# A change to a kernel

A Trainium2 kernel in raw Bass. Each change is traced through the code before it is run; then its result is given, and at the end why.

## The inputs

The reference program's inputs, by name, type and shape:

~~~text
x: float32 [16, 128, 256]
ctx_1024: float32 [16, 128, 256]
L0_attn_Wk: float32 [256, 256]
L0_attn_Wv: float32 [256, 256]
L0_attn_Wo: float32 [256, 256]
L0_attn_freqs: float32 [256]
L0_ffn_router_w: float32 [8, 256]
L0_ffn_up_proj: float32 [8, 256, 512]
L0_ffn_down_proj: float32 [8, 256, 256]
~~~

## The kernel

This version passes the check below. Parts that the changes do not touch are left out, as marked.

~~~python
from contextlib import ExitStack
import numpy as np
import concourse.bass as bass
from concourse import mybir
ALU = mybir.AluOpType
ACT = mybir.ActivationFunctionType
AX_X = mybir.AxisListType.X
F32 = mybir.dt.float32
F32R = mybir.dt.float32r
F16 = mybir.dt.float16
I32 = mybir.dt.int32
P = 128
B, T, D = 16, 128, 256
KC = D // P
PAIRS = B // 2
E, DH = 8, 256
TOPK = 2
N = B * T
TILES = (N * TOPK + E * (P - 1)) // P
EPS = 1e-5
GAMMA = 0.96875
MASKED = 1e30
SKIP = 4 * N
ROUND = 12582912.0
TWO_PI = 2.0 * np.pi
TURN_HI = 6.28125
TURN_MID = float(np.float32(np.round((TWO_PI - TURN_HI) * 2.0 ** 21) / 2.0 ** 21))
TURN_LO = float(np.float32(TWO_PI - TURN_HI - TURN_MID))
SIN_MAX = 3.1415925
DVE_ROWS, POOL_ROWS, ACT_ROWS = range(0, 13), range(13, 20), range(20, TOPK * B)
C_DECAY, C_TRI, C_IDENT, C_ONE, C_ROW = 0, P, 2 * P, 3 * P, 3 * P + 1
C_PREF = C_ROW + P
C_CODE = C_PREF + E
C_END = C_CODE + TOPK * B
H_STRICT, H_ONES, H_ROW, H_CODE = 0, P, 2 * P, 3 * P
H_END = H_CODE + TOPK * B
W_UP, W_DOWN = 0, KC * 2 * DH
W_END = W_DOWN + KC * D
LATE = 4
FILL = ((0, 3, 2, 0, 0), (7, 4, 3, 5, 0), (15, 0, 0, 0, 3))
RING = 3
ROW = D + TOPK
HELD = 8
BY_DVE = 6
HALF = 63.5
# ... lines 46 to 65 left out
def decoder_block(nc, x, xT, ctxt, ctxT, wvT, woT, freq, routerT, weights, consts, halves, out):
    with ExitStack() as scope:
        def sb(name, shape, dt=F32):
            return scope.enter_context(nc.sbuf_tensor(name, shape, dt))
        def ps(name, shape, dt=F32):
            return scope.enter_context(nc.psum_tensor(name, shape, dt))
        def sem(name):
            return scope.enter_context(nc.semaphore(name))
        const = sb("const", [P, C_END])
        wv = sb("wv", [P, KC, D])
# ... lines 76 to 79 left out
        angle = sb("angle", [P, 2, D])
        turns = sb("turns", [P, 2, D])
        rem = sb("rem", [P, 2, D])
# ... lines 83 to 92 left out
        def part_of_space(words, dt=F32):
            taken[0] += words
            return space[:, taken[0] - words:taken[0]].bitcast(dt)
# ... lines 96 to 99 left out
        turned = work[:, 3, :, :].rearrange("p q (h d) -> p q h d", h=2)
        back = sb("back", [P, 2, 2, D])
        got = part_of_space(2 * KC * T).rearrange("p (q k t) -> p q k t", q=2, k=KC)
        st1 = sb("st1", [P, 2, 6])
# ... lines 104 to 119 left out
        logits = sb("logits", [P, B, E])
        eps = sb("eps", [P, 1])
        unused = sb("unused", [P, 1])
        w_hi = sb("w_hi", [P, E, W_END], F32R)
        w_lo = sb("w_lo", [P, E, W_END], F32R)
# ... lines 125 to 140 left out
        ties = sb("ties", [P, B, E])
        key = sb("key", [P, B, E])
        kmax = sb("kmax", [P, B])
        pick = sb("pick", [P, TOPK, B, E])
# ... lines 145 to 160 left out
        row_neg = sb("row_neg", [P, TOPK * B])
        off = back[:].rearrange("p q h d -> p (q h d)").bitcast(F16)[:, 0:len(ACT_ROWS) * P].rearrange(
            "p (n r) -> p n r", r=P)
        row_hot = part_of_space(TOPK * B * P // 2, F16).rearrange("p (n r) -> p n r", r=P)
# ... lines 165 to 170 left out
        padding = sb("padding", [P, TILES])
        past = angle[:].rearrange("p h d -> p (h d)")[:, 0:TILES * E].rearrange("p (t e) -> p t e", e=E)
        expert = sb("expert", [P, TILES])
        gather_idx = sb("gather_idx", [P, TILES], I32)
        scatter_idx = sb("scatter_idx", [P, TILES], I32)
        expert_idx = sb("expert_idx", [P, TILES], I32)
        xs_hi, xs_lo, hid_hi, hid_lo = ([parts[:, RING * n + s, :, :] for s in range(RING)] for n in range(4))
        silu, hid = cs[:, 0, :], cs[:, 1, :]
        x2_dram = nc.dram_tensor("x2_dram", (N, ROW), F32, kind="Internal").ap()
        y_dram = nc.dram_tensor("y_dram", (TOPK * N, D), F32, kind="Internal").ap()
        x2_pairs = x2_dram.rearrange("(j t q) d -> j t q d", q=2, t=T)[:, :, :, 0:D]
        gate_rows = x2_dram.rearrange("(j t q) d -> t j q d", q=2, t=T)[:, :, :, D:ROW]
        y_pairs = y_dram.rearrange("(j t n) d -> j t (n d)", t=T, n=2 * TOPK)
        p_v = ps("p_v", [P, 2, D])
        p_c = ps("p_c", [P, 2, 2, D])
        p_y = ps("p_y", [P, 2, D])
        p_t = ps("p_t", [P, 2, KC, T])
        p_s = ps("p_s", [P, 2 * D])
        p_a = ps("p_a", [P, 2, D])
        p_r = ps("p_r", [P, 2 * D])
        r1, r2 = p_y, p_a
        scores = p_s[:, 0:2 * T].rearrange("p (q s) -> p q s", q=2)
        rowsum = p_r[:, 0:2]
        plog = p_r[:, 64:64 + 2 * E].rearrange("p (q e) -> p q e", q=2)
        p_idle = [p_v[:, 0, 0:P], p_c[:, 0, 0, 0:P]]
        p_place = p_v[:].rearrange("p q d -> p (q d)")[:, 0:(B + 1) * E].rearrange("p (b e) -> p b e", e=E)
        p_inv = p_y[:].rearrange("p q d -> p (q d)")[:, 0:TILES]
        p_up = [p_v[:], p_c[:, 0, :, :], p_c[:, 1, :, :]]
        p_xt = p_y[:].rearrange("p q d -> p (q d)")[:, 0:D].rearrange("p (k t) -> p k t", k=KC)
        p_ht = p_t[:, 0, :, :]
        p_down = [p_s[:, 0:D], p_a[:, 0, :], p_r[:, 0:D]]
        rs3_again = p_a[:, 1, 0:2 * PAIRS].rearrange("p (j q) -> p j q", q=2)
        tri = const[:, C_TRI:C_TRI + P]
        ident = const[:, C_IDENT:C_IDENT + P]
        decay = const[:, C_DECAY:C_DECAY + P].rearrange("p (a s) -> p a s", a=1).to_broadcast([P, 2, T])
        const_in, half_in, wv_in, proj_in, freq_in = (sem(n) for n in (
            "const_in", "half_in", "wv_in", "proj_in", "freq_in"))
        carried = sem("carried")
        w_ok = [sem(f"w_ok{s}") for s in range(2)]
        hi_ok, lo_ok = sem("hi_ok"), sem("lo_ok")
        gate_ok, row_no_ok, row_hot2_ok = sem("gate_ok"), sem("row_no_ok"), sem("row_hot2_ok")
        off_ok, row_hot3_ok = sem("off_ok"), sem("row_hot3_ok")
        route, shift_ok, exp_ok, chosen_ok, place_ok = (sem(n) for n in (
            "route", "shift_ok", "exp_ok", "chosen_ok", "place_ok"))
        row_hot_ok, tile_hot_ok, inv_ok, index_ok, x2_saved = (sem(n) for n in (
            "row_hot_ok", "tile_hot_ok", "inv_ok", "index_ok", "x2_saved"))
        xs_ok = [sem(f"xs_ok{s}") for s in range(HELD)]
# ... lines 218 to 233 left out
        wvhi_ok, wvlo_ok, xThi_ok, xTlo_ok = (sem(n) for n in ("wvhi_ok", "wvlo_ok", "xThi_ok", "xTlo_ok"))
        angle_ok, sine_ok, cosine_ok, rotor_ok = (sem(n) for n in ("angle_ok", "sine_ok", "cosine_ok", "rotor_ok"))
        eps_ok = sem("eps_ok")
        clear_ok = sem("clear_ok")
        v_ok, turned_ok, sums_ok, back_ok, got_ok, y_ok = (sem(n) for n in (
# ... lines 239 to 248 left out
        def pipeline(engine, step, first=-1):
            def fixed(i):
                step(i, i % 2, lambda k: 0 <= i + k < PAIRS)
            for i in range(first, 2):
                fixed(i)
            with engine.Fori(1, PAIRS // 2 - 1) as half:
                step(2 * half, 0, lambda k: True)
                step(2 * half + 1, 1, lambda k: True)
            for i in range(PAIRS - 2, PAIRS + 2):
                fixed(i)
        def tile_pipeline(step):
            def fixed(k):
                step(k, lambda d: ((k + d) % RING, (k + d) // RING), lambda d: 0 <= k + d < TILES)
            for k in range(-1, TILES + 2):
                fixed(k)
        block = scope.enter_context(nc.Block())
        @block.sync
        def _(sp):
            def flat(v):
                names = "abcd"[:len(v.shape) - 1]
                return v.rearrange(f"p {' '.join(names)} -> p ({' '.join(names)})")
            def load(tile, src, ok, j, s):
                sp.dma_start(flat(tile[s]), src[bass.ds(j, 1), :, :].rearrange("a p n -> p (a n)")).then_inc(ok[s], 16)
            def step(i, s, has):
                if has(2):
                    if isinstance(i, int) and i == 0:
                        sp.wait_ge(v_ok, 1)
                    elif has(0):
                        sp.wait_ge(xTlo_ok, i)
                    load(xT_in, xT, xT_ok, i + 2, s)
                if has(1):
                    if has(-1):
                        sp.wait_ge(r1_ok, i)
                    load(x_in, x, x_ok, i + 1, 1 - s)
                    if has(-1):
                        sp.wait_ge(lo_ok, i)
                    load(w_in, weights, w_ok, i + 1, 1 - s)
                if has(-2):
                    sp.wait_ge(x2_ok, i - 1)
                    sp.dma_start(x2_pairs[bass.ds(i - 2, 1), :, :, :].rearrange("a t q d -> t (a q) d"),
                                 x2[s][:]).then_inc(x2_out[s], 16)
                if has(1):
                    if has(-1):
                        sp.wait_ge(sc_ok, i)
                    load(cT_in, ctxT, cT_ok, i + 1, 1 - s)
                    if has(-1):
                        sp.wait_ge(cs_ok, i)
                    load(c_in, ctxt, c_ok, i + 1, 1 - s)
                if has(-2):
                    sp.wait_ge(x2_out[s], 8 * (i - s))
                    sp.sem_inc(x2_free, 1)
            sp.sem_inc(x2_free, 2)
            sp.dma_start(freqs[:], freq).then_inc(freq_in, 16)
            load(xT_in, xT, xT_ok, 0, 0)
            sp.dma_start(wv[:], wvT).then_inc(wv_in, 16)
            sp.dma_start(const[:], consts).then_inc(const_in, 16)
            sp.dma_start(wo[:], woT).then_inc(proj_in, 16)
            step(-1, 1, lambda k: k in (1, 2))
            sp.dma_start(wr[:], routerT).then_inc(router_in, 16)
            sp.dma_start(half[:], halves).then_inc(half_in, 16)
            pipeline(sp, step, 0)
            sp.sem_inc(x2_saved, 1)
            sp.wait_ge(gate_ok, 2)
            for q in range(2):
                sp.dma_start(gate_rows[:, :, q, :], gate_pair[:].rearrange("p (j q) c -> p j q c", q=2)[:, :, q, :]).then_inc(
                    gates_saved, 16)
            for s in range(HELD):
                sp.wait_ge(put_ok[s], 16 * len(range(s, TILES, HELD)))
            for j in range(PAIRS):
                sp.dma_start(y_all[:, j, :, :, :].rearrange("p q c d -> p (q c d)"), y_pairs[j]).then_inc(y_back[j], 16)
            for j in range(PAIRS):
                if j < BY_DVE:
                    sp.wait_ge(res_ok, 2 * j + 2)
                    sp.dma_start(out[j], res[:, j, :, :].rearrange("p q d -> p (q d)")).then_inc(out_ok, 16)
                else:
                    sp.wait_ge(res_ok, BY_DVE + j + 1)
                    sp.dma_start(out[j][:, 0:D], res[:, j, 0, :]).then_inc(out_ok, 16)
                    sp.wait_ge(res2_ok, j - BY_DVE + 1)
                    sp.dma_start(out[j][:, D:], res[:, j, 1, :]).then_inc(out_ok, 16)
            sp.wait_ge(out_ok, 16 * (2 * PAIRS - BY_DVE))
        @block.tensor
        def _(pe):
            def keep_busy(matmuls, data, bank):
                for _ in range(matmuls):
                    nc.tensor.matmul(p_idle[bank], data, data, start=True, stop=True)
            pe.wait_ge(zeros_ok, 1)
            keep_busy(10, key[:].rearrange("p b e -> p (b e)"), 1)
            pe.wait_ge(wv_in, 16)
            def values(q, first):
                terms = ((xT_in[0], wv),) if first else ((xT_hi, wv_hi), (xT_hi, wv_lo), (xT_lo, wv_hi))
                for n, (xT_part, wv_part) in enumerate(terms):
                    for k in range(KC):
                        last = nc.tensor.matmul(p_v[:, q, :], xT_part[:, q, k, :], wv_part[:, k, :],
                                                start=(n == k == 0), stop=(n == len(terms) - 1 and k == KC - 1))
                return last
            def step(i, s, has):
                if isinstance(i, int) and i == 0:
                    pe.wait_ge(const_in, 16)
                    pe.wait_ge(proj_in, 16)
                    pe.wait_ge(wvlo_ok, 1)
                if isinstance(i, int) and i == 1:
                    pe.wait_ge(router_in, 16)
                idle = FILL[i - PAIRS + 1] if isinstance(i, int) and i >= PAIRS - 1 else (0, 0, 0, 0, 0)
                if has(0):
                    pe.wait_ge(turned_ok, i + 1)
                    for q in range(2):
                        for h in range(2):
                            for k in range(KC):
                                last = nc.tensor.matmul(p_c[:, q, h, k * T:(k + 1) * T],
                                                        turned[:, q, h, k * P:(k + 1) * P], tri,
                                                        start=True, stop=True)
                    last.then_inc(sums_ok, 1)
                if has(-1):
                    keep_busy(idle[0], ident, 0)
                    pe.wait_ge(x1_ok, i)
                    for q in range(2):
                        for k in range(KC):
                            last = nc.tensor.transpose(p_t[:, q, k, :], x1[1 - s][:, q, k * P:(k + 1) * P], ident)
                    last.then_inc(t1_ok, 1)
                if has(1):
# ... lines 369 to 375 left out
                if has(-1):
                    keep_busy(idle[1], ident, 0)
                    pe.wait_ge(cT_ok[1 - s], 8 * (i - 1 - (1 - s)) + 16)
                    pe.wait_ge(x1T_ok, i)
# ... lines 380 to 388 left out
                if has(-1):
                    keep_busy(idle[2], ident, 0)
                    pe.wait_ge(att_ok, i)
                    for q in range(2):
                        last = nc.tensor.matmul(rowsum[:, q:q + 1], att[:, q, :], const[:, C_ONE:C_ONE + 1],
                                                start=True, stop=True)
                    last.then_inc(sum_ok, 1)
# ... lines 396 to 402 left out
                if has(-2):
                    if not has(-1):
                        keep_busy(idle[0], ident, 0)
                    pe.wait_ge(x2_ok, i - 1)
                    if has(-1):
                        pe.wait_ge(x1T_ok, i)
                    for q in range(2):
                        for k in range(KC):
                            last = nc.tensor.transpose(p_t[:, q, k, :], x2[s][:, q, k * P:(k + 1) * P], ident)
                    last.then_inc(t2_ok, 1)
                if has(-1):
                    keep_busy(idle[3], ident, 0)
                    pe.wait_ge(cs_ok, i)
                    if has(-2):
                        pe.wait_ge(r2_ok, i - 1)
                    for q in range(2):
                        last = nc.tensor.matmul(p_a[:, q, :], att[:, q, :], cs[:, q, :], start=True, stop=True)
                    last.then_inc(av_ok, 1)
                if has(-2):
                    keep_busy(idle[4], ident, 0)
                    pe.wait_ge(x2T_ok, i - 1)
                    if has(-1):
# ... lines 425 to 432 left out
            def before(first, end, new):
                return nc.tensor.matmul(p_place[:, first:end, :], half[:, H_STRICT:H_STRICT + P], chosen[:, first:end, :],
                                        start=new, stop=True, skip_group_check=True)
            def above(b, new):
                return nc.tensor.matmul(p_place[:, b + 1:, :], half[:, H_ONES:H_ONES + P],
                                        chosen[:, b:b + 1, :].to_broadcast([P, B - b, E]),
                                        start=new, stop=True, skip_group_check=True)
# ... lines 440 to 443 left out
            for b in range(1, B - LATE):
                above(b, False)
            keep_busy(5, ident, 1)
            pe.wait_ge(chosen_ok, 3)
            before(B - LATE, B, False)
            for b in range(B - LATE, B):
                last = above(b, False)
            last.then_inc(place_ok, 1)
            keep_busy(20, ident, 1)
            pe.wait_ge(row_hot3_ok, 1)
            pe.wait_ge(tile_hot_ok, 1)
# ... lines 455 to 464 left out
            last.then_inc(inv_ok, 1)
            keep_busy(12, ident, 1)
            pe.wait_ge(index_ok, 1)
            def split_product(dst, lhs_hi, lhs_lo, col, width, start):
                n = 0
                for lhs, w in ((lhs_hi, w_hi), (lhs_hi, w_lo), (lhs_lo, w_hi)):
                    for k in range(KC):
                        last = nc.tensor.matmul(dst, lhs[:, k, :],
                                                w[:].rearrange("p e n -> p (e n)")[:, bass.ds(start + col + k * width, width)],
                                                start=(n == 0), stop=(n == 3 * KC - 1))
                        n += 1
                return last
            count = [0]
            def weights_at(k, name):
                count[0] += 1
                register = pe.alloc_register(f"{name}{count[0]}")
                pe.reg_load(register, expert_idx[0:1, bass.ds(k, 1)])
                return pe.snap(register, donate=True, min_val=0, max_val=(E - 1) * W_END)
            def tile(k, at, has):
# ... lines 484 to 487 left out
                if has(1):
# ... lines 489 to 492 left out
                    for c in range(KC):
                        last = nc.tensor.transpose(p_xt[:, c, :], xs[s][:, c * P:(c + 1) * P], ident)
                    last.then_inc(xt_ok, 1)
                if has(0):
# ... lines 497 to 499 left out
                        pe.wait_ge(hid_ok, k - 2)
                    split_product(p_up[s], xs_hi[s], xs_lo[s], W_UP, 2 * DH, up_at).then_inc(up_ok, 1)
                if has(-1):
                    pe.wait_ge(hid_ok, k)
                    if has(-2):
                        pe.wait_ge(hlo_ok, k - 1)
                    for c in range(KC):
                        last = nc.tensor.transpose(p_ht[:, c, :], hid[:, c * P:(c + 1) * P], ident)
                    last.then_inc(ht_ok, 1)
                if has(-2):
                    s, _ = at(-2)
                    pe.wait_ge(hlo_ok, k - 1)
                    if has(-5):
                        pe.wait_ge(ys_ok, k - 4)
                    split_product(p_down[s], hid_hi[s], hid_lo[s], W_DOWN, D, down_at).then_inc(down_ok, 1)
            tile_pipeline(tile)
        @block.vector
        def _(dve):
            nc.vector.memset(chosen[:, B, :], 0.0).then_inc(chosen_ok, 1)
            for n in range(4):
                nc.vector.memset(upto[n][:], 0.0).then_inc(clear_ok, 1)
            dve.wait_ge(freq_in, 16)
            nc.vector.memset(eps[:], EPS).then_inc(eps_ok, 1)
            nc.vector.memset(eps3[:], 4.0 * EPS).then_inc(eps_ok, 1)
            count = [0]
            def after(ins):
                count[0] += 1
                ins.then_inc(angle_ok, 1)
                dve.wait_ge(angle_ok, count[0])
            def angles(h):
                a, t, r = angle[:, h, :], turns[:, h, :], rem[:, h, :]
                if h == 0:
                    after(nc.vector.tensor_scalar(a, frow, tok, None, ALU.mult))
                else:
                    for k in range(KC):
                        after(nc.vector.tensor_scalar(angle[:, 1, k * T:(k + 1) * T], const[:, C_ROW:C_ROW + P],
                                                      fcol[:, k:k + 1], None, ALU.mult))
                after(nc.vector.tensor_scalar(t, a, 1.0 / TWO_PI, ROUND, ALU.mult, ALU.add))
                after(nc.vector.tensor_scalar(r, t, -ROUND, None, ALU.add))
                after(nc.vector.scalar_tensor_tensor(t, r, -TURN_HI, a, ALU.mult, ALU.add))
            def arguments(h):
                a, t, r = angle[:, h, :], turns[:, h, :], rem[:, h, :]
                after(nc.vector.scalar_tensor_tensor(a, r, -TURN_MID, t, ALU.mult, ALU.add))
                after(nc.vector.scalar_tensor_tensor(t, r, -TURN_LO, a, ALU.mult, ALU.add))
                nc.vector.tensor_scalar(a, t, SIN_MAX, -SIN_MAX, ALU.min, ALU.max).then_inc(sine_ok, 1)
                dve.wait_ge(sine_ok, h + 1)
                after(nc.vector.scalar_tensor_tensor(t, a, -1.0, a, ALU.mult, ALU.min))
                nc.vector.tensor_scalar(r, t, np.pi / 2, None, ALU.add).then_inc(cosine_ok, 1)
            angles(0)
            arguments(0)
            dve.wait_ge(const_in, 16)
            angles(1)
            def statistics(j, src, st, mv, r_ok, st_ok, mv_ok):
                dve.wait_ge(r_ok, j + 1)
                for q in range(2):
                    nc.vector.bn_stats(st[:, q, :], src[:, q, :]).then_inc(st_ok, 1)
                dve.wait_ge(st_ok, 2 * j + 2)
                dve.sem_inc(carried, 1)
                for q in range(2):
                    nc.vector.bn_aggr(mv[:, q, :], st[:, q, :]).then_inc(mv_ok, 1)
            def normalise(j, src, mv, sd, rs, dst, sd_ok, rs_ok, dst_ok):
                dve.wait_ge(sd_ok, j + 1)
                nc.vector.reciprocal(rs[:], sd[:]).then_inc(rs_ok, 1)
                dve.wait_ge(rs_ok, j + 1)
                for q in range(2):
                    last = nc.vector.tensor_scalar(dst[:, q, :], src[:, q, :], mv[:, q, 0:1], rs[:, q:q + 1],
                                                   ALU.subtract, ALU.mult)
                last.then_inc(dst_ok, 1)
            def turn(j):
                dve.wait_ge(v_ok, j + 1)
                for q in range(2):
                    last = nc.vector.tensor_tensor(
                        turned[:, q, :, :], p_v[:, q:q + 1, :].to_broadcast([P, 2, D]), rotor[:, 0, :, :], ALU.mult)
                last.then_inc(turned_ok, 1)
            links = [0]
            def link(ins):
                links[0] += 1
                ins.then_inc(route, 1)
                dve.wait_ge(route, links[0])
            def select(first, end, c):
                b = slice(first, end)
                def over_e(v):
                    return v.unsqueeze(2).to_broadcast([P, end - first, E])
                pref = const[:, C_PREF:C_PREF + E].unsqueeze(1).to_broadcast([P, end - first, E])
                dve.wait_ge(logits_ok, end // 2)
                link(nc.vector.tensor_reduce(top[:, c, b], seen[c][:, b, :], AX_X, ALU.max))
                link(nc.vector.tensor_tensor(ties[:, b, :], seen[c][:, b, :], over_e(top[:, c, b]), ALU.is_equal))
                link(nc.vector.tensor_tensor(key[:, b, :], ties[:, b, :], pref, ALU.mult))
                link(nc.vector.tensor_reduce(kmax[:, b], key[:, b, :], AX_X, ALU.max))
                link(nc.vector.tensor_tensor(pick[:, c, b, :], key[:, b, :], over_e(kmax[:, b]), ALU.is_equal))
                if c == 0:
                    link(nc.vector.scalar_tensor_tensor(masked[:, b, :], pick[:, 0, b, :], -MASKED, logits[:, b, :],
                                                        ALU.mult, ALU.add))
                else:
                    nc.vector.tensor_tensor(chosen[:, b, :], pick[:, 0, b, :], pick[:, 1, b, :], ALU.add).then_inc(chosen_ok, 1)
            def step(i, s, has):
                if has(-2):
                    dve.wait_ge(av_ok, i - 1)
                    nc.vector.tensor_tensor(r2[:], p_a[:], x1[s][:], ALU.add).then_inc(r2_ok, 1)
                if has(-1):
                    normalise(i - 1, r1, mv1, sd1, rs1, x1[1 - s], sd1_ok, rs1_ok, x1_ok)
                if has(0):
                    dve.wait_ge(sums_ok, i + 1)
                    if isinstance(i, int) and i == 0:
                        dve.wait_ge(rotor_ok, 4)
                    if has(-1):
                        dve.wait_ge(got_ok, i)
                    for q in range(2):
                        last = nc.vector.tensor_tensor(back[:, q, :, :], p_c[:, q, :, :], rotor[:, 1, :, :], ALU.mult)
                    last.then_inc(back_ok, 1)
                if has(-2):
                    statistics(i - 2, r2, st2, mv2, r2_ok, st2_ok, mv2_ok)
                if isinstance(i, int) and i == PAIRS:
                    select(0, B - LATE, 0)
                if has(-1):
                    dve.wait_ge(sc_ok, i)
                    nc.vector.tensor_tensor(att[:], scores, decay, ALU.mult).then_inc(att_ok, 1)
                if has(-2):
                    dve.wait_ge(x2_free, i - 1)
                    normalise(i - 2, r2, mv2, sd2, rs2, x2[s], sd2_ok, rs2_ok, x2_ok)
                if has(-1):
                    dve.wait_ge(vabs_ok, i)
                    nc.vector.tensor_scalar(vmax[:], vabs[:], 1.0, None, ALU.max).then_inc(vmax_ok, 1)
                    dve.wait_ge(vmax_ok, i)
                    nc.vector.reciprocal(vinv[:], vmax[:]).then_inc(vinv_ok, 1)
                if isinstance(i, int) and i == PAIRS:
                    select(0, B - LATE, 1)
                if has(1):
                    if isinstance(i, int) and i == -1:
                        dve.wait_ge(rotor_ok, 2)
                    turn(i + 1)
                    if isinstance(i, int) and i == -1:
                        arguments(1)
                if has(0):
                    dve.wait_ge(y_ok, i + 1)
                    dve.wait_ge(x_ok[s], 8 * (i - s) + 16)
                    nc.vector.tensor_tensor(r1[:], p_y[:], x_in[s], ALU.add).then_inc(r1_ok, 1)
                    statistics(i, r1, st1, mv1, r1_ok, st1_ok, mv1_ok)
            pipeline(dve, step)
# ... lines 639 to 643 left out
            def both(a, b):
                links[0] += 2
                a.then_inc(route, 1)
                b.then_inc(route, 1)
                dve.wait_ge(route, links[0])
            both(nc.vector.tensor_tensor(placed[:], pick[:], p_place[:, 0:B, :].unsqueeze(1).to_broadcast([P, TOPK, B, E]),
                                         ALU.mult),
                 nc.vector.tensor_scalar(need[:], p_place[:, B, :], HALF, 1.0 / P, ALU.add, ALU.mult))
            both(nc.vector.tensor_reduce(rank[:], placed[:].rearrange("p c b e -> p (c b) e"), AX_X, ALU.add),
                 nc.vector.tensor_scalar(upto[0][:, E:], need[:], ROUND, -ROUND, ALU.add, ALU.add))
            def running(n):
                by = 2 ** n
                return nc.vector.tensor_tensor(upto[n + 1][:, E:], upto[n][:, E:], upto[n][:, E - by:2 * E - by], ALU.add)
            both(nc.vector.tensor_scalar(part[:], rank[:], -HALF, 1.0 / P, ALU.add, ALU.mult), running(0))
            both(nc.vector.tensor_scalar(tile_in[:], part[:], ROUND, -ROUND, ALU.add, ALU.add), running(1))
            nc.vector.scalar_tensor_tensor(row_no[:], tile_in[:], -float(P), rank[:], ALU.mult, ALU.add).then_inc(row_no_ok, 1)
            nc.vector.scalar_tensor_tensor(row_neg[:], tile_in[:], float(P), rank[:], ALU.mult, ALU.subtract).then_inc(row_no_ok, 1)
            link(running(2))
            base = upto[3][:, E - 1:2 * E - 1].unsqueeze(1).unsqueeze(1).to_broadcast([P, TOPK, B, E])
            link(nc.vector.tensor_tensor(placed[:], pick[:], base, ALU.mult))
            link(nc.vector.tensor_reduce(tile_from[:], placed[:].rearrange("p c b e -> p (c b) e"), AX_X, ALU.add))
            link(nc.vector.tensor_tensor(tile_no[:], tile_from[:], tile_in[:], ALU.add))
            tiles_row = half[:, H_ROW:H_ROW + TILES].unsqueeze(1).to_broadcast([P, TOPK * B, TILES])
            link(nc.vector.tensor_tensor(tile_is, tiles_row, tile_no[:].unsqueeze(2).to_broadcast([P, TOPK * B, TILES]),
# ... lines 668 to 670 left out
            dve.wait_ge(exp_ok, 1)
            link(nc.vector.tensor_tensor(tsum[:], expd[:, 0, :], expd[:, 1, :], ALU.add))
            link(nc.vector.reciprocal(tinv[:], tsum[:]))
            link(nc.vector.scalar_tensor_tensor(gate[:], expd[:], 2.0, tinv[:].unsqueeze(1).to_broadcast([P, TOPK, B]),
# ... lines 675 to 678 left out
            for n in DVE_ROWS:
                nc.vector.tensor_scalar(row_hot[:, n, :], half[:, H_ROW:H_ROW + P], row_no[:, n:n + 1],
                                        const[:, C_CODE + n:C_CODE + n + 1], ALU.is_equal, ALU.mult).then_inc(row_hot_ok, 1)
            dve.wait_ge(inv_ok, 1)
            link(nc.vector.tensor_copy(code[:], p_inv))
            link(nc.vector.scalar_tensor_tensor(coded[:], code[:], -1.0, code[:], ALU.mult, ALU.max))
            nc.vector.tensor_scalar(gather_idx[:], coded[:], -1.0, 0.0, ALU.add, ALU.max).then_inc(gather_ok, 1)
            link(nc.vector.tensor_tensor(past, const[:, C_ROW:C_ROW + TILES].unsqueeze(2).to_broadcast([P, TILES, E]),
                                         upto[3][:, E:].unsqueeze(1).to_broadcast([P, TILES, E]), ALU.is_ge))
            link(nc.vector.tensor_reduce(expert[:], past, AX_X, ALU.add))
            nc.vector.tensor_scalar(expert_idx[:], expert[:], float(E - 1), float(W_END), ALU.min, ALU.mult).then_inc(index_ok, 1)
            nc.vector.tensor_scalar(token[:], coded[:], -1.0, 0.0, ALU.add, ALU.max).then_inc(index_ok, 1)
            nc.vector.tensor_scalar(second[:], code[:], 0.0, None, ALU.is_lt).then_inc(index_ok, 1)
            nc.vector.tensor_scalar(first_pick[:], code[:], 0.0, None, ALU.is_ge).then_inc(index_ok, 1)
            nc.vector.tensor_scalar(padding[:], code[:], 0.0, float(SKIP), ALU.is_equal, ALU.mult).then_inc(index_ok, 1)
            dve.wait_ge(index_ok, 5)
            link(nc.vector.scalar_tensor_tensor(coded[:], token[:], 2.0, second[:], ALU.mult, ALU.add))
            nc.vector.tensor_tensor(scatter_idx[:], coded[:], padding[:], ALU.add).then_inc(scatter_ok, 1)
            def tile(k, at, has):
                if has(1):
# ... lines 699 to 712 left out
                if has(-2):
# ... lines 714 to 716 left out
                    nc.vector.scalar_tensor_tensor(row, p_down[at(-2)[0]], gate_at[:, k - 2:k - 1], row,
                                                   ALU.mult, ALU.add).then_inc(ys_ok, 1)
            tile_pipeline(tile)
            for j in range(PAIRS + 1):
                if j < PAIRS:
                    dve.wait_ge(r3_ok, j + 1)
                    for q in range(2):
                        nc.vector.bn_stats(st3[:, j, q, :], res[:, j, q, :]).then_inc(st3_ok, 1)
                if j > 0:
                    dve.wait_ge(sd3_ok, j)
                    nc.vector.reciprocal(rs3_again[:, j - 1, :], sd3[:, j - 1, :]).then_inc(rs3_ok, 1)
                    nc.vector.reciprocal(rs3[:, j - 1, :], sd3[:, j - 1, :]).then_inc(rs3_ok, 1)
                if j < PAIRS:
                    dve.wait_ge(st3_ok, 2 * j + 2)
                    for q in range(2):
                        nc.vector.bn_aggr(mv3[:, j, q, :], st3[:, j, q, :]).then_inc(mv3_ok, 1)
                if j > 0:
                    dve.wait_ge(rs3_ok, 2 * j)
                    nc.vector.scalar_tensor_tensor(shift3[:, j - 1, :], mv3[:, j - 1, :, 0], -1.0, rs3_again[:, j - 1, :],
                                                   ALU.mult, ALU.mult).then_inc(shift3_ok, 1)
                if j > BY_DVE:
                    nc.vector.tensor_scalar(res[:, j - 1, 1, :], res[:, j - 1, 1, :], mv3[:, j - 1, 1, 0:1],
                                            rs3[:, j - 1, 1:2], ALU.subtract, ALU.mult).then_inc(res2_ok, 1)
        @block.scalar
        def _(act):
            act.wait_ge(wv_in, 16)
            nc.scalar.activation(wv_hi, wv[:], ACT.Copy).then_inc(wvhi_ok, 1)
            for h in range(2):
                if h == 1:
                    act.wait_ge(xT_ok[1], 16)
                    nc.scalar.activation(xT_hi, xT_in[1], ACT.Copy).then_inc(xThi_ok, 1)
                act.wait_ge(sine_ok, h + 1)
                nc.scalar.activation(rotor[:, h, 1, :], angle[:, h, :], ACT.Sin).then_inc(rotor_ok, 1)
                act.wait_ge(cosine_ok, h + 1)
                nc.scalar.activation(rotor[:, h, 0, :], rem[:, h, :], ACT.Sin).then_inc(rotor_ok, 1)
            act.wait_ge(eps_ok, 2)
            def step(i, s, has):
                if has(-1):
                    act.wait_ge(mv1_ok, 2 * i)
                    nc.scalar.activation(sd1[:], mv1[:, :, 1], ACT.Sqrt, bias=eps[:]).then_inc(sd1_ok, 1)
                    act.wait_ge(t1_ok, i)
                    nc.scalar.activation(x1T[:], p_t[:], ACT.Copy).then_inc(x1T_ok, 1)
                if has(-2):
                    act.wait_ge(mv2_ok, 2 * i - 2)
                    nc.scalar.activation(sd2[:], mv2[:, :, 1], ACT.Sqrt, bias=eps[:]).then_inc(sd2_ok, 1)
                if has(-1):
                    act.wait_ge(sum_ok, i)
                    nc.scalar.activation(vabs[:], rowsum, ACT.Abs).then_inc(vabs_ok, 1)
                if has(2) and has(0):
                    act.wait_ge(xT_ok[s], 8 * (i - s) + 32)
                    act.wait_ge(v_ok, i + 2)
                    nc.scalar.activation(xT_hi, xT_in[s], ACT.Copy).then_inc(xThi_ok, 1)
                if has(0):
                    act.wait_ge(w_ok[s], 8 * (i - s) + 16)
                    nc.scalar.activation(w_hi[:, bass.ds(i, 1), :].rearrange("p a n -> p (a n)"), w_in[s],
                                         ACT.Copy).then_inc(hi_ok, 1)
                if has(-2):
                    act.wait_ge(t2_ok, i - 1)
                    nc.scalar.activation(x2T[:], p_t[:], ACT.Copy).then_inc(x2T_ok, 1)
                    act.wait_ge(lg_ok, i - 1)
                    nc.scalar.activation(logits[:, bass.ds(2 * (i - 2), 2), :], plog, ACT.Copy).then_inc(logits_ok, 1)
            pipeline(act, step)
            act.wait_ge(shift_ok, 1)
            nc.scalar.activation(expd[:], shifted[:], ACT.Exp).then_inc(exp_ok, 1)
            act.wait_ge(half_in, 16)
            act.wait_ge(row_no_ok, 2)
            for n in ACT_ROWS:
                nc.scalar.activation(off[:, n - ACT_ROWS[0], :], half[:, H_ROW:H_ROW + P], ACT.Abs,
                                     bias=row_neg[:, n:n + 1]).then_inc(off_ok, 1)
            act.wait_ge(off_ok, len(ACT_ROWS))
            nc.scalar.activation(row_hot[:, ACT_ROWS[0]:, :], off, ACT.Relu, bias=const[:, C_ONE:C_ONE + 1],
                                 scale=-1.0).then_inc(row_hot3_ok, 1)
            nc.scalar.activation(unused[:], eps[:], ACT.Silu)
            def tile(k, at, has):
                if has(1):
                    s, _ = at(1)
                    act.wait_ge(xt_ok, k + 2)
                    nc.scalar.activation(xs_hi[s], p_xt, ACT.Copy).then_inc(xhi_ok, 1)
                    gates = xs[(k + 1) % HELD][:, D:ROW]
                    if k == -1:
                        act.wait_ge(index_ok, 5)
                    nc.scalar.activation(gate_at[:, k + 1:k + 2], first_pick[:, k + 1:k + 2], ACT.Identity,
                                         scale=gates[:, 1:2], bias=gates[:, 0:1]).then_inc(gate_at_ok, 1)
                if has(0):
                    s, _ = at(0)
                    act.wait_ge(up_ok, k + 1)
                    if has(-1):
                        act.wait_ge(hid_ok, k)
                    gate_rows = p_up[s].rearrange("p q d -> p (q d)")[:, 0:DH]
                    nc.scalar.activation(silu, gate_rows, ACT.Silu).then_inc(silu_ok, 1)
                if has(-1):
                    s, _ = at(-1)
                    act.wait_ge(ht_ok, k)
                    if has(-4):
                        act.wait_ge(down_ok, k - 3)
                    nc.scalar.activation(hid_hi[s], p_ht, ACT.Copy).then_inc(hhi_ok, 1)
            tile_pipeline(tile)
            nc.scalar.activation(unused[:], eps[:], ACT.Sqrt)
            for j in range(PAIRS + 1):
                if j < PAIRS:
                    act.wait_ge(mv3_ok, 2 * j + 2)
                    nc.scalar.activation(sd3[:, j, :], mv3[:, j, :, 1], ACT.Sqrt, bias=eps3[:]).then_inc(sd3_ok, 1)
                if j > 0:
                    act.wait_ge(shift3_ok, j)
                    for q in range(2 if j <= BY_DVE else 1):
                        nc.scalar.activation(res[:, j - 1, q, :], res[:, j - 1, q, :], ACT.Identity,
                                             scale=rs3[:, j - 1, q:q + 1], bias=shift3[:, j - 1, q:q + 1]).then_inc(res_ok, 1)
        @block.gpsimd
        def _(pool):
            nc.gpsimd.memset(key[:], 0.0).then_inc(zeros_ok, 1)
            pool.wait_ge(wvhi_ok, 1)
            nc.gpsimd.tensor_tensor(wv_lo, wv[:], wv_hi.bitcast(F32), ALU.subtract).then_inc(wvlo_ok, 1)
            def step(i, s, has):
                if has(0):
                    pool.wait_ge(back_ok, i + 1)
                    if has(-1):
                        pool.wait_ge(y_ok, i)
                    nc.gpsimd.tensor_tensor(got, back[:, :, 0, :].rearrange("p q (k t) -> p q k t", k=KC),
                                            back[:, :, 1, :].rearrange("p q (k t) -> p q k t", k=KC), ALU.add).then_inc(got_ok, 1)
                if has(-1):
                    pool.wait_ge(c_ok[1 - s], 8 * (i - 1 - (1 - s)) + 16)
                    pool.wait_ge(vinv_ok, i)
                    if has(-2):
                        pool.wait_ge(av_ok, i - 1)
                    for q in range(2):
                        last = nc.gpsimd.tensor_tensor(cs[:, q, :], c_in[1 - s][:, q, :], vinv[:, q:q + 1].to_broadcast([P, D]), ALU.mult)
                    last.then_inc(cs_ok, 1)
                if has(2):
                    pool.wait_ge(xThi_ok, i + 2)
                    nc.gpsimd.tensor_tensor(xT_lo, xT_in[s], xT_hi.bitcast(F32), ALU.subtract).then_inc(xTlo_ok, 1)
                if has(0):
                    pool.wait_ge(hi_ok, i + 1)
                    nc.gpsimd.tensor_tensor(w_lo[:, bass.ds(i, 1), :].rearrange("p a n -> p (a n)"), w_in[s],
                                            w_hi[:, bass.ds(i, 1), :].rearrange("p a n -> p (a n)").bitcast(F32),
                                            ALU.subtract).then_inc(lo_ok, 1)
            pipeline(pool, step)
            pool.wait_ge(half_in, 16)
            pool.wait_ge(row_no_ok, 1)
            for n in POOL_ROWS:
                nc.gpsimd.tensor_scalar(row_hot[:, n, :], half[:, H_ROW:H_ROW + P], row_no[:, n:n + 1],
                                        const[:, C_CODE + n:C_CODE + n + 1], ALU.is_equal, ALU.mult).then_inc(row_hot2_ok, 1)
            def gather(k):
                if k >= HELD:
                    pool.wait_ge(put_ok[k % HELD], 16 * (k // HELD))
                nc.gpsimd.indirect_dma_start(xs[k % HELD], None, x2_dram,
                                             bass.IndirectOffsetOnAxis(ap=gather_idx[:, k:k + 1], axis=0)).then_inc(
                                                 xs_ok[k % HELD], 16)
            pool.wait_ge(x2_saved, 1)
            pool.wait_ge(gates_saved, 32)
            pool.wait_ge(gather_ok, 1)
            for k in range(RING):
                gather(k)
            def tile(k, at, has):
                if has(4):
                    gather(k + 4)
                if k == 2:
                    pool.wait_ge(scatter_ok, 1)
                if has(-2):
                    s = (k - 2) % HELD
                    pool.wait_ge(ys_ok, k - 1)
                    nc.gpsimd.indirect_dma_start(
                        y_dram, bass.IndirectOffsetOnAxis(ap=scatter_idx[:, k - 2:k - 1], axis=0),
                        xs[s][:, 0:D], None, bounds_check=TOPK * N - 1, oob_is_err=False).then_inc(put_ok[s], 16)
            tile_pipeline(tile)
            for j in range(PAIRS):
                pool.wait_ge(y_back[j], 16)
                nc.gpsimd.tensor_tensor(res[:, j, :, :], y_all[:, j, :, 0, :], y_all[:, j, :, 1, :], ALU.add).then_inc(r3_ok, 1)
def kernel(**inputs):
    import numpy as _np
# ... lines 886 to 889 left out
    def rows(v):
        return v.reshape(PAIRS, 2, T, D).transpose(0, 2, 1, 3).reshape(PAIRS, P, 2 * D)
    def columns(v):
        return v.reshape(PAIRS, 2, T, KC, P).transpose(0, 4, 1, 3, 2).reshape(PAIRS, P, 2 * D)
    def chunked(v):
        return v.reshape(KC, P, v.shape[-1]).transpose(1, 0, 2)
    consts, halves = shape_constants()
    freqs = a["L0_attn_freqs"]
    arrays = {
        "x": rows(a["x"]), "xT": columns(a["x"]),
        "ctxt": rows(a["ctx_1024"]), "ctxT": columns(a["ctx_1024"]),
        "wvT": chunked(a["L0_attn_Wv"].T), "woT": chunked(a["L0_attn_Wo"].T),
        "freq": _np.concatenate([_np.broadcast_to(freqs, (P, D)), freqs.reshape(KC, P).T,
                                 _np.arange(P, dtype=freqs.dtype)[:, None]], axis=1),
        "routerT": chunked(a["L0_ffn_router_w"].T),
        "weights": _np.concatenate([
# ... lines 906 to 911 left out
    args = {k: nc.dram_tensor(f"in_{k}", v.shape, _mybir.dt.from_np(v.dtype), kind="ExternalInput").ap()
            for k, v in arrays.items()}
    out = nc.dram_tensor("out_0", (PAIRS, P, 2 * D), _mybir.dt.float32, kind="ExternalOutput").ap()
# ... lines 915 to 919 left out
~~~

## The check

Each version is built for the chip and then run in the instruction-level simulator with its race detector on. The run must end, and the outputs must be finite and agree with the reference within bounds. A version can fail by a data race, a semaphore race, a deadlock, NaN or inf, wrong values, a read of memory that it has not written, or a refusal by the build. The simulator fills memory that was never written with NaN and refuses most reads of bytes that still belong to an earlier tile.

## Change 1, to the kernel above

~~~diff
--- before.py
+++ after.py
@@ -193,6 +193,7 @@
         rowsum = p_r[:, 0:2]
         plog = p_r[:, 64:64 + 2 * E].rearrange("p (q e) -> p q e", q=2)
         p_idle = [p_v[:, 0, 0:P], p_c[:, 0, 0, 0:P]]
+        step_angle, step_turns = [angle[:, 0, :], p_a[:, 0, :]], [turns[:, 0, :], p_a[:, 1, :]]
         p_place = p_v[:].rearrange("p q d -> p (q d)")[:, 0:(B + 1) * E].rearrange("p (b e) -> p b e", e=E)
         p_inv = p_y[:].rearrange("p q d -> p (q d)")[:, 0:TILES]
         p_up = [p_v[:], p_c[:, 0, :, :], p_c[:, 1, :, :]]
@@ -300,7 +301,6 @@
             sp.sem_inc(x2_free, 2)
             sp.dma_start(freqs[:], freq).then_inc(freq_in, 16)
             load(xT_in, xT, xT_ok, 0, 0)
-            sp.dma_start(wv[:], wvT).then_inc(wv_in, 16)
             sp.dma_start(const[:], consts).then_inc(const_in, 16)
             sp.dma_start(wo[:], woT).then_inc(proj_in, 16)
             step(-1, 1, lambda k: k in (1, 2))
@@ -332,7 +332,7 @@
                 for _ in range(matmuls):
                     nc.tensor.matmul(p_idle[bank], data, data, start=True, stop=True)
             pe.wait_ge(zeros_ok, 1)
-            keep_busy(10, key[:].rearrange("p b e -> p (b e)"), 1)
+            keep_busy(7, key[:].rearrange("p b e -> p (b e)"), 1)
             pe.wait_ge(wv_in, 16)
             def values(q, first):
                 terms = ((xT_in[0], wv),) if first else ((xT_hi, wv_hi), (xT_hi, wv_lo), (xT_lo, wv_hi))
@@ -344,6 +344,7 @@
             def step(i, s, has):
                 if isinstance(i, int) and i == 0:
                     pe.wait_ge(const_in, 16)
+                    keep_busy(8, ident, 1)
                     pe.wait_ge(proj_in, 16)
                     pe.wait_ge(wvlo_ok, 1)
                 if isinstance(i, int) and i == 1:
@@ -518,33 +519,33 @@
             nc.vector.memset(chosen[:, B, :], 0.0).then_inc(chosen_ok, 1)
             for n in range(4):
                 nc.vector.memset(upto[n][:], 0.0).then_inc(clear_ok, 1)
-            dve.wait_ge(freq_in, 16)
             nc.vector.memset(eps[:], EPS).then_inc(eps_ok, 1)
             nc.vector.memset(eps3[:], 4.0 * EPS).then_inc(eps_ok, 1)
+            dve.wait_ge(freq_in, 16)
             count = [0]
             def after(ins):
                 count[0] += 1
                 ins.then_inc(angle_ok, 1)
                 dve.wait_ge(angle_ok, count[0])
             def angles(h):
-                a, t, r = angle[:, h, :], turns[:, h, :], rem[:, h, :]
+                a, t, r = step_angle[h], step_turns[h], rem[:, h, :]
                 if h == 0:
                     after(nc.vector.tensor_scalar(a, frow, tok, None, ALU.mult))
                 else:
                     for k in range(KC):
-                        after(nc.vector.tensor_scalar(angle[:, 1, k * T:(k + 1) * T], const[:, C_ROW:C_ROW + P],
+                        after(nc.vector.tensor_scalar(a[:, k * T:(k + 1) * T], const[:, C_ROW:C_ROW + P],
                                                       fcol[:, k:k + 1], None, ALU.mult))
                 after(nc.vector.tensor_scalar(t, a, 1.0 / TWO_PI, ROUND, ALU.mult, ALU.add))
+            def arguments(h):
+                a, t, r = step_angle[h], step_turns[h], rem[:, h, :]
                 after(nc.vector.tensor_scalar(r, t, -ROUND, None, ALU.add))
                 after(nc.vector.scalar_tensor_tensor(t, r, -TURN_HI, a, ALU.mult, ALU.add))
-            def arguments(h):
-                a, t, r = angle[:, h, :], turns[:, h, :], rem[:, h, :]
                 after(nc.vector.scalar_tensor_tensor(a, r, -TURN_MID, t, ALU.mult, ALU.add))
                 after(nc.vector.scalar_tensor_tensor(t, r, -TURN_LO, a, ALU.mult, ALU.add))
-                nc.vector.tensor_scalar(a, t, SIN_MAX, -SIN_MAX, ALU.min, ALU.max).then_inc(sine_ok, 1)
+                nc.vector.tensor_scalar(angle[:, h, :], t, SIN_MAX, -SIN_MAX, ALU.min, ALU.max).then_inc(sine_ok, 1)
                 dve.wait_ge(sine_ok, h + 1)
-                after(nc.vector.scalar_tensor_tensor(t, a, -1.0, a, ALU.mult, ALU.min))
-                nc.vector.tensor_scalar(r, t, np.pi / 2, None, ALU.add).then_inc(cosine_ok, 1)
+                after(nc.vector.scalar_tensor_tensor(a, t, -1.0, angle[:, h, :], ALU.mult, ALU.min))
+                nc.vector.tensor_scalar(r, a, np.pi / 2, None, ALU.add).then_inc(cosine_ok, 1)
             angles(0)
             arguments(0)
             dve.wait_ge(const_in, 16)
@@ -739,6 +740,9 @@
                                             rs3[:, j - 1, 1:2], ALU.subtract, ALU.mult).then_inc(res2_ok, 1)
         @block.scalar
         def _(act):
+            act.dma_start(wv[:], wvT).then_inc(wv_in, 16)
+            act.wait_ge(eps_ok, 2)
+            nc.scalar.activation(unused[:], eps[:], ACT.Sin)
             act.wait_ge(wv_in, 16)
             nc.scalar.activation(wv_hi, wv[:], ACT.Copy).then_inc(wvhi_ok, 1)
             for h in range(2):
@@ -749,7 +753,6 @@
                 nc.scalar.activation(rotor[:, h, 1, :], angle[:, h, :], ACT.Sin).then_inc(rotor_ok, 1)
                 act.wait_ge(cosine_ok, h + 1)
                 nc.scalar.activation(rotor[:, h, 0, :], rem[:, h, :], ACT.Sin).then_inc(rotor_ok, 1)
-            act.wait_ge(eps_ok, 2)
             def step(i, s, has):
                 if has(-1):
                     act.wait_ge(mv1_ok, 2 * i)
@@ -825,6 +828,7 @@
         def _(pool):
             nc.gpsimd.memset(key[:], 0.0).then_inc(zeros_ok, 1)
             pool.wait_ge(wvhi_ok, 1)
+            pool.wait_ge(cosine_ok, 1)
             nc.gpsimd.tensor_tensor(wv_lo, wv[:], wv_hi.bitcast(F32), ALU.subtract).then_inc(wvlo_ok, 1)
             def step(i, s, has):
                 if has(0):
~~~

### Trace

1. The hunks, in order.
 - Names: adds `step_angle` and `step_turns`; entry 0 is `angle[:, 0, :]` / `turns[:, 0, :]`, entry 1 is `p_a[:, 0, :]` / `p_a[:, 1, :]`.
 - SP: drops the `wv` load (`wv_in`).
 - PE: warm-up matmuls go from 10 to 7, on `key`, bank entry 1 (`p_c`).
 - PE: 8 matmuls on `ident` into `p_c[:, 0, 0, 0:P]`, at i = 0.
 - DVE: the `freq_in` wait moves after the two `eps` memsets; `angles`/`arguments` take their scratch from the lists; two instructions move from `angles` to `arguments`; the clamp and negation change operands.
 - ACT: issues the `wv` load, waits on `eps_ok`, runs a Sin into `unused`; the old `eps_ok` wait goes.
 - Pool: a new wait `cosine_ok` >= 1.

2. Load of `wv`. `act.dma_start(wv[:], wvT).then_inc(wv_in, 16)` is the only remaining increment of `wv_in`, so it reaches 16 once. PE and ACT both still wait for 16, and Pool reads `wv` after `wvhi_ok`, which ACT raises after that wait. The Trainium skill allows a plain load from ACT as HWDGE and makes the full 16 the sign that all data landed. This closes.

3. `eps` and the early Sin. DVE sets `eps` and `eps3` with one `eps_ok` each, before anything that waits for a load. ACT waits for 2 and then reads `eps`. Later Sqrt reads by ACT come after the same wait in its queue. `unused` is written here and later by Silu and Sqrt on the same engine and nothing printed reads it. The value Sin(1e-5) is finite. No cycle: DVE needs nothing from ACT before `eps_ok` reaches 2.

4. PE filler at i = 0. `keep_busy(8, ident, 1)` stands after `pe.wait_ge(const_in, 16)`, so `ident` has landed. The target is `p_c[:, 0, 0, 0:P]`. The first real group into `p_c` comes later in the same step with `start=True`, and MATMULs complete in program order. DVE's first read of `p_c` waits for `sums_ok` 1, which comes after the fillers. The seven matmuls read `key` after `zeros_ok`, as the ten did. Closed.

5. Pool wait. `cosine_ok` is raised only by DVE, once per `arguments` call. The first comes from `arguments(0)`, which needs `freq_in` and DVE's own links. PE needs `wvlo_ok` only at i = 0, and `arguments(0)` does not depend on PE. No cycle comes from it.

6. Scratch in PSUM, h = 1. `p_a` is [128, 2, 256] fp32, 2048 bytes per partition, one bank.
 - Writes are fp32 by DVE, legal. The inputs are (const), (a), (t), (r, a), (r, t), (r, a), (t), (t, `angle[:, 1, :]`), (a). Each pair holds one PSUM tensor, since r is `rem` and `angle` is SBUF. The skill's limit of one PSUM input per VectorE instruction holds.
 - Each step but the clamp goes through `after`, and the clamp through `sine_ok` 2; the last one, into `rem`, is ordered by `cosine_ok`.
 - Who else uses `p_a` early? The printed PE write is the `av` matmul, first at i = 1 after `att_ok` 1. DVE raises `att_ok` in its step 1, after `arguments(1)` in its step -1. So the bank is free of PE in that window. `rs3_again` and `p_down[1]` come long after.

7. Scratch, h = 1, order of calls. `angles(1)` now stops at t = rounded turns in `p_a[:, 1, :]`; `arguments(1)` runs after `turn(0)` and picks it up from the same names. `turn(0)` writes `turned` and reads `p_v`, touching neither. The two moved instructions keep their order with the rest, so the reduced argument is unchanged.

8. Scratch, h = 0, by hand. a = `angle[:, 0, :]`, t = `turns[:, 0, :]`, r = `rem[:, 0, :]`.
 - a = product; t = scaled plus ROUND; r = t - ROUND; t = a - hi·r; a = t - mid·r; t = a - lo·r. All chained with `after`.
 - Clamp: `nc.vector.tensor_scalar(angle[:, h, :], t, SIN_MAX, -SIN_MAX, ALU.min, ALU.max).then_inc(sine_ok, 1)` leaves the sine argument in `angle[:, 0, :]`, `sine_ok` = 1.
 - Next: `after(nc.vector.scalar_tensor_tensor(a, t, -1.0, angle[:, h, :], ALU.mult, ALU.min))`. The output a is `angle[:, 0, :]` again, the tile that was just published.
 Who may be reading it?

9. ACT, h = 0: `act.wait_ge(sine_ok, h + 1)` then `nc.scalar.activation(rotor[:, h, 1, :], angle[:, h, :], ACT.Sin).then_inc(rotor_ok, 1)`. Both this read and the DVE write need only `sine_ok` >= 1. Does DVE wait for the read? Its waits between clamp and overwrite are just `dve.wait_ge(sine_ok, h + 1)`; its first `rotor_ok` wait is in step -1, after `arguments(0)`. So nothing orders the read against the overwrite. Before the change, the negation wrote t, in `turns`, and read a, so the published tile stayed untouched.

10. What the race does to values. The overwrite stores min(-x, x) = -|x| where x was. ACT may still be waiting on `wv_in` and doing the `wv_hi` copy when `sine_ok` reaches 1, so the new value can well be there first; the sine would then lose its sign for positive x, finite but wrong. The cosine is unaffected: r = -|x| + pi/2 goes to `rem[:, 0, :]` under `cosine_ok`.

11. The same question for h = 1: a is `p_a[:, 0, :]` while ACT reads `angle[:, 1, :]`, and no later DVE write touches that half until `past`, whose lines follow many waits. Only h = 0 collides.

12. Weighing. Build legality, the moved load and the semaphore totals hold up, and the PSUM scratch is ordered. The one fault is the unordered pair on `angle[:, 0, :]`, DVE write against ACT read, present on every schedule because no wait separates them. The race detector should meet it near the start, before any output comparison could show wrong signs of the sine. The forecast is a data race, with wrong values as the lesser alternative.

Verdict before the run: it fails with a data race (chance of passing: 3 in 100).

### Result

The version failed with a data race.

~~~text
RaceCondition: Single-core race (core 0)
READ(angle) without proper synchronization with prior op WRITE(angle) which is DVE instruction #15, but this READ is only synchronized with DVE instructions through #14.
Prior Instruction I-2967 : DVE TensorScalarPtr wait:S[sine_ok]>=1 out=[dt.float32@angle_set:[[512, 128], [1, 256]]] in=[dt.float32@turns_set:[[512, 128], [1, 256]], -1, dt.float32@angle_set:[[512, 128], [1, 256]]] op0=AluOpType.mult reverse0=False op1=AluOpType.min reverse1=False apply_transpose=False is_tensor_scalar_addr=False is_scalar_tensor_tensor=True is_tensor_tensor_scan=False negate_second_output=False  update:S[angle_ok]++1
Current Instruction I-3895 : ACT Activation wait:S[sine_ok]>=1 out=[dt.float32@rotor_set+256:[[1024, 128], [1, 256]]] in=[dt.float32@angle_set:[[512, 128], [1, 256]], 0, 1, 0] func=ActivationFunctionType.Sin  update:S[rotor_ok]++1
~~~

## Trying a fix

Steps 8 and 9 found it: DVE #15, the negation, writes `angle` unordered against the first ACT Sin into `rotor`, whose `sine_ok` >= 1 covers only #14, the clamp. Writing the negation back to `t` and reading `t` for the cosine leaves the published half alone.

~~~diff
--- before.py
+++ after.py
@@ -545,6 +545,6 @@
                 nc.vector.tensor_scalar(angle[:, h, :], t, SIN_MAX, -SIN_MAX, ALU.min, ALU.max).then_inc(sine_ok, 1)
                 dve.wait_ge(sine_ok, h + 1)
-                after(nc.vector.scalar_tensor_tensor(a, t, -1.0, angle[:, h, :], ALU.mult, ALU.min))
-                nc.vector.tensor_scalar(r, a, np.pi / 2, None, ALU.add).then_inc(cosine_ok, 1)
+                after(nc.vector.scalar_tensor_tensor(t, t, -1.0, angle[:, h, :], ALU.mult, ALU.min))
+                nc.vector.tensor_scalar(r, t, np.pi / 2, None, ALU.add).then_inc(cosine_ok, 1)
             angles(0)
             arguments(0)
~~~

After the clamp, DVE writes only `t` and `rem`, so ACT's read of `angle` has no later writer until `past`. The clamp's read of `t` is finished by the `sine_ok` wait. The negation is elementwise in place over one identical pattern, with one PSUM input at h = 1, and no semaphore count changes. The remaining risk is a second fault hidden behind this early one, perhaps in the use of `p_a` beside a left-out line. Chance of passing: 88 in 100.

The patched version passed the check.

The run confirms that the race on `angle` is gone and that no second fault shows in the check; the patched version was not run on a chip. The patch cures the fault: it adds no wait and keeps the PSUM scratch, the moved load and ACT's overlap with the cosine steps. It changes the operands of the negation and of the pi/2 add only. The two changed lines serve both halves, and no other printed place needs mending.

## Why change 1 failed

The deciding rule, from the Trainium skill's architecture page, is that engines run independently and that unsynced access to the same memory is a real hazard. Before the change the negation wrote `t` in `turns`, so no wait for ACT's read was needed. A chip can be harmed, if the overwrite lands before the read; not run.

The trace in hindsight. The forecast was right, and by the real cause. Steps 8 and 9 decided it, and they hold.

Step 6, on `p_a` being free of PE in the window, rested partly on left-out PE lines. The patched version keeps that PSUM scratch, the ACT load of `wv` and Pool's `cosine_ok` wait, so those doubts are settled for the simulator only. Wrong values, named as the lesser alternative, would be the same fault's effect; the patched version does not have it.

To carry over. When scratch names are bound to other buffers or an instruction's output is changed, check after each semaphore increment that publishes a buffer whether a later write under the scratch name reaches those same bytes, and whether that write is ordered after the read, directly or through other waits, and not merely after the publishing increment.
